# Query/key rotation in the local attention: one vector multiply per operand into a joint buffer, a reordered table, and the half swap moved into the Pool add

A Trainium2 kernel in raw Bass, reviewed for correctness before it was run.

## The reference

~~~python
import numpy as np
import jax
import jax.numpy as jnp
def _softmax(x, axis=-1):
    return jax.nn.softmax(x, axis=axis)
def _gelu(x):
    return jax.nn.gelu(x, approximate=True)
def _silu(x):
    return jax.nn.silu(x)
def _sigmoid(x):
    return jax.nn.sigmoid(x)
def _layernorm(x, axis=-1, eps=1e-05):
    m = jnp.mean(x, axis=axis, keepdims=True)
    v = jnp.var(x, axis=axis, keepdims=True)
    return (x - m) / jnp.sqrt(v + eps)
def _scatter_add(tgt, idx, src, axis=0):
    return tgt.at[idx].add(src)
def _segment_sum(src, seg, n):
    return jax.ops.segment_sum(src, seg, n)
kernel_name = 'mk_recurrent_d1_jaxref_r8_69c168'
def setup_inputs(seed: int=0):
    np.random.seed(seed)
    _w = jnp.asarray
    def _L0_attn_setup():
        import jax, jax.numpy as jnp
        import numpy as np
        DIM = 128
        HEADS = 16
        HEAD_DIM = DIM // HEADS
        B, S = (4, 512)
        key = jax.random.key(seed)
        ks = jax.random.split(key, 8)
        sc = 1.0 / np.sqrt(DIM)
        return {'x': jax.random.normal(ks[0], (B, S, DIM), dtype=jnp.float32), 'Wq': jax.random.normal(ks[1], (DIM, DIM), dtype=jnp.float32) * sc, 'Wk': jax.random.normal(ks[2], (DIM, DIM), dtype=jnp.float32) * sc, 'Wv': jax.random.normal(ks[3], (DIM, DIM), dtype=jnp.float32) * sc, 'Wp': jax.random.normal(ks[4], (DIM, DIM), dtype=jnp.float32) * sc, 'bp': jnp.zeros((DIM,), dtype=jnp.float32), 'conv_w': jax.random.normal(ks[5], (DIM, 3), dtype=jnp.float32) * (1.0 / np.sqrt(3.0)), 'conv_b': jnp.zeros((DIM,), dtype=jnp.float32)}
    _L0_attn_in = _L0_attn_setup()
    def _L0_ffn_setup():
        import jax, jax.numpy as jnp
        import numpy as np
        DIM = 128
        DEPTH = 6
        HEADS = 16
        DIM_HEAD = 64
        WINDOW = 32
        INNER = HEADS * DIM_HEAD
        DIM_INNER = int(DIM * 4 * 2 / 3)
        QK_SCALE = 8.0
        def shift_tokens(t):
            a, s = jnp.split(t, 2, -1)
            s = jnp.pad(s, ((0, 0), (1, 0), (0, 0)))[:, :-1]
            return jnp.concatenate([a, s], -1)
        def l2norm(t):
            return t / jnp.maximum(jnp.linalg.norm(t, axis=-1, keepdims=True), 1e-12)
        def rotate_half(x):
            x1, x2 = jnp.split(x, 2, -1)
            return jnp.concatenate([-x2, x1], -1)
        def rotary_tables(n):
            half = jnp.arange(0, DIM_HEAD, 2, dtype=jnp.float32)
            inv_freq = 1.0 / 10000.0 ** (half / DIM_HEAD)
            t = jnp.arange(n, dtype=jnp.float32)
            freqs = t[:, None] * inv_freq[None, :]
            freqs = jnp.concatenate([freqs, freqs], -1)
            base_scale = (half + 0.4 * DIM_HEAD) / (1.4 * DIM_HEAD)
            power = (t - n // 2) / (WINDOW // 2)
            scale = base_scale[None, :] ** power[:, None]
            scale = jnp.concatenate([scale, scale], -1)
            return (freqs, scale)
        def local_attention(q, k, v):
            b, h, n, d = q.shape
            w = WINDOW
            nw = n // w
            bq = q.reshape(b, h, nw, w, d)
            bk = k.reshape(b, h, nw, w, d)
            bv = v.reshape(b, h, nw, w, d)
            def look(t):
                p = jnp.pad(t, ((0, 0), (0, 0), (1, 0), (0, 0), (0, 0)))
                return jnp.concatenate([p[:, :, :nw], p[:, :, 1:]], axis=3)
            bk2, bv2 = (look(bk), look(bv))
            seq = jnp.arange(n).reshape(nw, w)
            seq_p = jnp.pad(seq, ((1, 0), (0, 0)), constant_values=-1)
            jt = jnp.concatenate([seq_p[:nw], seq_p[1:]], axis=1)
            it = seq[:, :, None]
            jb = jt[:, None, :]
            mask = (it < jb) | (it > jb + w) | (jb == -1)
            sim = jnp.einsum('bhwie,bhwje->bhwij', bq, bk2) * QK_SCALE
            sim = jnp.where(mask, -jnp.finfo(sim.dtype).max, sim)
            attn = jax.nn.softmax(sim, -1)
            out = jnp.einsum('bhwij,bhwje->bhwie', attn, bv2)
            return out.reshape(b, h, n, d)
        def attn_layer(x, Wqkv, qs, ksc, Wo):
            b, n, _ = x.shape
            qkv = x @ Wqkv
            q, k, v = jnp.split(qkv, 3, -1)
            sh = lambda t: t.reshape(b, n, HEADS, DIM_HEAD).transpose(0, 2, 1, 3)
            q, k, v = (sh(q), sh(k), sh(v))
            q = l2norm(q) * qs
            k = l2norm(k) * ksc
            freqs, scale = rotary_tables(n)
            cos, sin = (jnp.cos(freqs), jnp.sin(freqs))
            q = q * cos * scale + rotate_half(q) * sin * scale
            inv = 1.0 / scale
            k = k * cos * inv + rotate_half(k) * sin * inv
            out = local_attention(q, k, v)
            out = out.transpose(0, 2, 1, 3).reshape(b, n, INNER)
            return out @ Wo
        def ffn_layer(x, g, bln, W1, b1, W2, b2):
            mu = x.mean(-1, keepdims=True)
            var = ((x - mu) ** 2).mean(-1, keepdims=True)
            xn = (x - mu) / jnp.sqrt(var + 1e-05) * g + bln
            hg = xn @ W1 + b1
            a, gate = jnp.split(hg, 2, -1)
            return a * jax.nn.gelu(gate, approximate=False) @ W2 + b2
        key = jax.random.key(seed)
        ks = jax.random.split(key, 8)
        B, N = (2, 256)
        init = lambda k, shape: jax.random.normal(k, shape, jnp.float32) * 0.02
        return {'x': jax.random.normal(ks[0], (B, N, DIM), jnp.float32), 'Wqkv': init(ks[1], (DEPTH, DIM, 3 * INNER)), 'q_scale': jnp.ones((DEPTH, DIM_HEAD), jnp.float32), 'k_scale': jnp.ones((DEPTH, DIM_HEAD), jnp.float32), 'Wo': init(ks[2], (DEPTH, INNER, DIM)), 'ln_g': jnp.ones((DEPTH, DIM), jnp.float32), 'ln_b': jnp.zeros((DEPTH, DIM), jnp.float32), 'W1': init(ks[3], (DEPTH, DIM, 2 * DIM_INNER)), 'b1': jnp.zeros((DEPTH, 2 * DIM_INNER), jnp.float32), 'W2': init(ks[4], (DEPTH, DIM_INNER, DIM)), 'b2': jnp.zeros((DEPTH, DIM), jnp.float32)}
    _L0_ffn_in = _L0_ffn_setup()
    _d = {'L0_attn_x': _L0_attn_in['x'], 'L0_attn_Wq': _L0_attn_in['Wq'], 'L0_attn_Wk': _L0_attn_in['Wk'], 'L0_attn_Wv': _L0_attn_in['Wv'], 'L0_attn_Wp': _L0_attn_in['Wp'], 'L0_attn_bp': _L0_attn_in['bp'], 'L0_attn_conv_w': _L0_attn_in['conv_w'], 'L0_attn_conv_b': _L0_attn_in['conv_b'], 'L0_ffn_Wqkv': _L0_ffn_in['Wqkv'], 'L0_ffn_q_scale': _L0_ffn_in['q_scale'], 'L0_ffn_k_scale': _L0_ffn_in['k_scale'], 'L0_ffn_Wo': _L0_ffn_in['Wo'], 'L0_ffn_ln_g': _L0_ffn_in['ln_g'], 'L0_ffn_ln_b': _L0_ffn_in['ln_b'], 'L0_ffn_W1': _L0_ffn_in['W1'], 'L0_ffn_b1': _L0_ffn_in['b1'], 'L0_ffn_W2': _L0_ffn_in['W2'], 'L0_ffn_b2': _L0_ffn_in['b2']}
    _x0 = _d['L0_attn_x']
    _d['L0_attn_x'] = jax.random.normal(jax.random.fold_in(jax.random.key(seed), 1), (8, 256, 128), dtype=_x0.dtype)
    del _x0
    return _d
def reference(L0_attn_x, L0_attn_Wq, L0_attn_Wk, L0_attn_Wv, L0_attn_Wp, L0_attn_bp, L0_attn_conv_w, L0_attn_conv_b, L0_ffn_Wqkv, L0_ffn_q_scale, L0_ffn_k_scale, L0_ffn_Wo, L0_ffn_ln_g, L0_ffn_ln_b, L0_ffn_W1, L0_ffn_b1, L0_ffn_W2, L0_ffn_b2):
    def _L0_attn_ref(x, Wq, Wk, Wv, Wp, bp, conv_w, conv_b):
        import jax, jax.numpy as jnp
        import numpy as np
        DIM = 128
        HEADS = 16
        HEAD_DIM = DIM // HEADS
        B, S = (4, 512)
        b, s, d = x.shape
        def split_heads(t):
            return t.reshape(b, s, HEADS, HEAD_DIM).transpose(0, 2, 1, 3)
        q = split_heads(x @ Wq.T)
        k = split_heads(x @ Wk.T)
        v = split_heads(x @ Wv.T)
        q = jax.nn.elu(q) + 1.0
        k = jax.nn.elu(k) + 1.0
        kv_state = jnp.einsum('bhnd,bhne->bhde', k, v)
        k_state = k.sum(axis=2)
        attn_out = jnp.einsum('bhnd,bhde->bhne', q, kv_state)
        denom = jnp.maximum(jnp.einsum('bhnd,bhd->bhn', q, k_state), 1e-06)[..., None]
        attn_out = (attn_out / denom).transpose(0, 2, 1, 3).reshape(b, s, d)
        xp = jnp.pad(x, ((0, 0), (1, 1), (0, 0)))
        local = xp[:, :-2, :] * conv_w[:, 0] + xp[:, 1:-1, :] * conv_w[:, 1] + xp[:, 2:, :] * conv_w[:, 2] + conv_b
        return (attn_out + local) @ Wp.T + bp
    def _L0_ffn_ref(x, Wqkv, q_scale, k_scale, Wo, ln_g, ln_b, W1, b1, W2, b2):
        import jax, jax.numpy as jnp
        import numpy as np
        DIM = 128
        DEPTH = 6
        HEADS = 16
        DIM_HEAD = 64
        WINDOW = 32
        INNER = HEADS * DIM_HEAD
        DIM_INNER = int(DIM * 4 * 2 / 3)
        QK_SCALE = 8.0
        def shift_tokens(t):
            a, s = jnp.split(t, 2, -1)
            s = jnp.pad(s, ((0, 0), (1, 0), (0, 0)))[:, :-1]
            return jnp.concatenate([a, s], -1)
        def l2norm(t):
            return t / jnp.maximum(jnp.linalg.norm(t, axis=-1, keepdims=True), 1e-12)
        def rotate_half(x):
            x1, x2 = jnp.split(x, 2, -1)
            return jnp.concatenate([-x2, x1], -1)
        def rotary_tables(n):
            half = jnp.arange(0, DIM_HEAD, 2, dtype=jnp.float32)
            inv_freq = 1.0 / 10000.0 ** (half / DIM_HEAD)
            t = jnp.arange(n, dtype=jnp.float32)
            freqs = t[:, None] * inv_freq[None, :]
            freqs = jnp.concatenate([freqs, freqs], -1)
            base_scale = (half + 0.4 * DIM_HEAD) / (1.4 * DIM_HEAD)
            power = (t - n // 2) / (WINDOW // 2)
            scale = base_scale[None, :] ** power[:, None]
            scale = jnp.concatenate([scale, scale], -1)
            return (freqs, scale)
        def local_attention(q, k, v):
            b, h, n, d = q.shape
            w = WINDOW
            nw = n // w
            bq = q.reshape(b, h, nw, w, d)
            bk = k.reshape(b, h, nw, w, d)
            bv = v.reshape(b, h, nw, w, d)
            def look(t):
                p = jnp.pad(t, ((0, 0), (0, 0), (1, 0), (0, 0), (0, 0)))
                return jnp.concatenate([p[:, :, :nw], p[:, :, 1:]], axis=3)
            bk2, bv2 = (look(bk), look(bv))
            seq = jnp.arange(n).reshape(nw, w)
            seq_p = jnp.pad(seq, ((1, 0), (0, 0)), constant_values=-1)
            jt = jnp.concatenate([seq_p[:nw], seq_p[1:]], axis=1)
            it = seq[:, :, None]
            jb = jt[:, None, :]
            mask = (it < jb) | (it > jb + w) | (jb == -1)
            sim = jnp.einsum('bhwie,bhwje->bhwij', bq, bk2) * QK_SCALE
            sim = jnp.where(mask, -jnp.finfo(sim.dtype).max, sim)
            attn = jax.nn.softmax(sim, -1)
            out = jnp.einsum('bhwij,bhwje->bhwie', attn, bv2)
            return out.reshape(b, h, n, d)
        def attn_layer(x, Wqkv, qs, ksc, Wo):
            b, n, _ = x.shape
            qkv = x @ Wqkv
            q, k, v = jnp.split(qkv, 3, -1)
            sh = lambda t: t.reshape(b, n, HEADS, DIM_HEAD).transpose(0, 2, 1, 3)
            q, k, v = (sh(q), sh(k), sh(v))
            q = l2norm(q) * qs
            k = l2norm(k) * ksc
            freqs, scale = rotary_tables(n)
            cos, sin = (jnp.cos(freqs), jnp.sin(freqs))
            q = q * cos * scale + rotate_half(q) * sin * scale
            inv = 1.0 / scale
            k = k * cos * inv + rotate_half(k) * sin * inv
            out = local_attention(q, k, v)
            out = out.transpose(0, 2, 1, 3).reshape(b, n, INNER)
            return out @ Wo
        def ffn_layer(x, g, bln, W1, b1, W2, b2):
            mu = x.mean(-1, keepdims=True)
            var = ((x - mu) ** 2).mean(-1, keepdims=True)
            xn = (x - mu) / jnp.sqrt(var + 1e-05) * g + bln
            hg = xn @ W1 + b1
            a, gate = jnp.split(hg, 2, -1)
            return a * jax.nn.gelu(gate, approximate=False) @ W2 + b2
        for i in range(DEPTH):
            x = attn_layer(shift_tokens(x), Wqkv[i], q_scale[i], k_scale[i], Wo[i]) + x
            x = ffn_layer(shift_tokens(x), ln_g[i], ln_b[i], W1[i], b1[i], W2[i], b2[i]) + x
        return x
    x = L0_attn_x
    xn = _layernorm(x, axis=-1)
    s = _L0_attn_ref(xn, L0_attn_Wq, L0_attn_Wk, L0_attn_Wv, L0_attn_Wp, L0_attn_bp, L0_attn_conv_w, L0_attn_conv_b)
    g = _silu(_L0_ffn_ref(xn, L0_ffn_Wqkv, L0_ffn_q_scale, L0_ffn_k_scale, L0_ffn_Wo, L0_ffn_ln_g, L0_ffn_ln_b, L0_ffn_W1, L0_ffn_b1, L0_ffn_W2, L0_ffn_b2))
    x = x + s * g
    return x
_drawn_inputs = setup_inputs
def setup_inputs(seed=0):
    import zlib
    import numpy as np
    out = dict(_drawn_inputs(seed))
    spreads = {'L0_attn_bp': (0.0, 0.1),
     'L0_attn_conv_b': (0.0, 0.1),
     'L0_ffn_q_scale': (1.0, 0.6),
     'L0_ffn_k_scale': (1.0, 0.6),
     'L0_ffn_ln_g': (1.0, 0.6),
     'L0_ffn_ln_b': (0.0, 0.8),
     'L0_ffn_b1': (0.0, 0.8),
     'L0_ffn_b2': (0.0, 0.1)}
    factors = {'L0_attn_Wq': 6.454, 'L0_attn_Wk': 3.438, 'L0_ffn_W1': 3.175, 'L0_ffn_W2': 3.13}
    for name, (base, spread) in spreads.items():
        noise = np.random.default_rng([zlib.crc32(name.encode()), seed]).standard_normal(out[name].shape)
        drawn = base * np.exp(spread * noise) if base else spread * noise
        out[name] = jnp.asarray(drawn.astype(out[name].dtype))
    for name, factor in factors.items():
        out[name] = (out[name] * factor).astype(out[name].dtype)
    return out
~~~

## The kernel before

This version passed the check below.

Parts that the change does not touch are left out, as marked.

~~~python
from contextlib import ExitStack
import numpy as np
import concourse.bass as bass
from concourse import mybir
F32 = mybir.dt.float32
F32R = mybir.dt.float32r
BF16 = mybir.dt.bfloat16
ALU = mybir.AluOpType
ACT = mybir.ActivationFunctionType
AX = mybir.AxisListType.X
P = 128
BATCHES, TOKENS, DIM = 8, 256, 128
DEPTH, HEADS, HEAD, WINDOW = 6, 16, 64, 32
INNER = HEADS * HEAD
FF = DIM * 4 * 2 // 3
QK_SCALE = 8.0
ALL = BATCHES * TOKENS
TILES = TOKENS // P
OCTET = 8 * HEAD
PAIRS = OCTET // P
CHUNKS = INNER // P
UNITS = 4
STEPS = DEPTH * BATCHES
LAG = 3
SLICES = 8
SLICE = 3 * INNER // SLICES
FF_ROWS = [min(P, FF - P * i) for i in range((FF + P - 1) // P)]
FF_N = len(FF_ROWS)
MASKED = -1.0e30
SQ_SCALE = 2.0 ** 16
LN_EPS = 1e-5
LINEAR_HEAD = DIM // HEADS
PRE_DVE = ["var", "newton_a", "newton_b", "rstd", "xn", "keep", "q_neg", "k_neg", "v_copy",
           "conv_mid", "conv_left", "conv_right", "q_feat", "k_feat", "kv_state", "k_state", "den",
           "den_inv", "attn", "mix"]
PRE_ACT = ["ln", "rsqrt", "q_exp", "k_exp"]
PRE_PE = ["qkv", "state", "read", "out"]
def build(nc, x, wq, wk, wv, wp, bp, conv_w, conv_b, wqkv, q_scale, k_scale, wo, ln_g, ln_b, w1, b1, w2, b2,
          rotary, masks, eye, head_block, out):
    with ExitStack() as ctx:
        def sb(name, shape, dt=F32):
            return ctx.enter_context(nc.sbuf_tensor(name, shape, dt))
        def bank(name):
            return ctx.enter_context(nc.psum_tensor(name, [P, 512], F32))
        def sem(name):
            return ctx.enter_context(nc.semaphore(name))
# ... lines 47 to 52 left out
        wo_sb = sb("wo_sb", [P, CHUNKS, DIM])
        w1_sb = sb("w1_sb", [P, 2 * FF])
        w2_sb = sb("w2_sb", [P, FF_N, DIM])
        b1_sb = sb("b1_sb", [P, 2 * FF_N])
        b2_sb = sb("b2_sb", [P, 1])
        ln_sb = sb("ln_sb", [P, 2])
        table = sb("table", [P, DEPTH * 4 * TILES * HEAD])
        ident = sb("ident", [P, P])
        ident_b = sb("ident_b", [P, P], BF16)
        mask_b = sb("mask_b", [P, TILES, 512], BF16)
        mean_w = sb("mean_w", [P, P])
        xs_hi = sb("xs_hi", [P, TOKENS], F32R)
        xs_lo = sb("xs_lo", [P, TOKENS], F32R)
        squares = sb("squares", [P, 2, 2 * OCTET])
        ssq = sb("ssq", [P, 2, 16])
        ssq_c = sb("ssq_c", [P, 2, 16])
        ssq_ln = sb("ssq_ln", [P, 2, 16])
        rn_0 = sb("rn_0", [P, 2, 16])
        rn_a = sb("rn_a", [P, 2, 16])
        rn_b = sb("rn_b", [P, 2, 16])
        rnorm = sb("rnorm", [P, 2, 16])
        qk = sb("qk", [P, 2, 2, OCTET])
        qk_rot = sb("qk_rot", [P, 2, 2, OCTET])
        q_t = sb("q_t", [P, 2, OCTET])
        k_t = sb("k_t", [P, 2, PAIRS, WINDOW + TOKENS])
        prob = sb("prob", [P, 2, OCTET])
        p_bd = sb("p_bd", [P, 2, PAIRS * 4, 2, WINDOW])
        row_max = sb("row_max", [P, 2, 8])
        row_sum = sb("row_sum", [P, 2, 8])
        row_inv = sb("row_inv", [P, 2, 8])
        v_own = sb("v_own", [P, UNITS, OCTET])
        v_back = sb("v_back", [P, UNITS, OCTET])
        attn_t = sb("attn_t", [P, CHUNKS, TOKENS])
        x_mid = sb("x_mid", [P, 2 * TOKENS])
        xs = sb("xs", [P, TOKENS])
        xc = sb("xc", [P, TOKENS])
        lnt = sb("lnt", [P, 6, TOKENS])
        xn = sb("xn", [P, TOKENS])
        ff_a = sb("ff_a", [P, FF_N, TOKENS])
        ff_g = sb("ff_g", [P, FF_N, TOKENS])
        pre = qk_rot[:].rearrange("p a b c -> p (a b c)")
        wqt, wkvt, wpt = attn_t[:, 0, 0:P], attn_t[:, 1, :], attn_t[:, 2, 0:P]
        bp_sb, conv_sb, convb_sb = attn_t[:, 3, 0:1], attn_t[:, 3, 1:4], attn_t[:, 3, 4:5]
        block_sb = attn_t[:, 4, 0:P]
        ones = attn_t[:, 5, 0:P]
        qsc = attn_t[:, 6:8, :].rearrange("p a b -> p (a b)")
        ksc = prob[:, 0, 0:DEPTH * HEAD]
        rot_sb = squares[:, 0, 0:4 * TILES * HEAD]
        mask_f = qk[:, 0].rearrange("p a b -> p (a b)")
        ps_q, ps_k, ps_v, ps_qs, ps_tk, ps_po, ps_a, ps_f = (
            bank(n) for n in ("ps_q", "ps_k", "ps_v", "ps_qs", "ps_tk", "ps_po", "ps_a", "ps_f"))
        x_loaded, consts_loaded, raw_loaded, out_stored = sem("x_loaded"), sem("consts_loaded"), sem("raw_loaded"), sem("out_stored")
        wo_loaded, w1_loaded, w2_loaded, ln_loaded = (sem("wo_loaded_0"), sem("wo_loaded_1")), sem("w1_loaded"), sem("w2_loaded"), sem("ln_loaded")
        v_shifted = [sem(f"v_shifted_{j}") for j in range(UNITS)]
        memset_done, zeros_ready = sem("memset_done"), sem("zeros_ready")
        consts_ready, table_ready, w_split, w_rounded = sem("consts_ready"), sem("table_ready"), sem("w_split"), sem("w_rounded")
        pre_mean, pre_centered, pre_squared, pre_var = (
            sem(n) for n in ("pre_mean", "pre_centered", "pre_squared", "pre_var"))
        pre_pe, pre_act, pre_dve = sem("pre_pe"), sem("pre_act"), sem("pre_dve")
        pool_passed = sem("pool_passed")
        x_ready, xs_rounded, xs_ready = sem("x_ready"), sem("xs_rounded"), sem("xs_ready")
        q_done, k_done, v_done = sem("q_done"), sem("k_done"), sem("v_done")
        tq_done, tk_done, pt_done, s_done, o_done = sem("tq_done"), sem("tk_done"), sem("pt_done"), sem("s_done"), sem("o_done")
        wo_half_done, wo_done, mean_done, var_done, ff1_done, ff2_done = sem("wo_half_done"), sem("wo_done"), sem("mean_done"), sem("var_done"), sem("ff1_done"), sem("ff2_done")
        q_squared, k_squared, v_copied, q_turned, k_turned, p_turned, exp_done, attn_copied = (
            sem(n) for n in ("q_squared", "k_squared", "v_copied", "q_turned", "k_turned", "p_turned", "exp_done", "attn_copied"))
        ssq_logged, rn_started, ln_squared, ln_logged, ln_started, ff1_copied, gelu_done, silu_exp = (
            sem(n) for n in ("ssq_logged", "rn_started", "ln_squared", "ln_logged", "ln_started", "ff1_copied", "gelu_done", "silu_exp"))
        q_scaled, k_scaled, ssq_done, ssq_clamped, rn_step, rnorm_done = (
            sem(n) for n in ("q_scaled", "k_scaled", "ssq_done", "ssq_clamped", "rn_step", "rnorm_done"))
# ... lines 123 to 127 left out
        def live(u):
            return not isinstance(u, int) or 0 <= u < UNITS * STEPS
        def live_batch(m):
            return not isinstance(m, int) or 0 <= m < STEPS
        def wait(eng, s, value):
            if not isinstance(value, int) or value > 0:
                eng.wait_ge(s, value)
        def columns(m):
            if isinstance(m, int):
                return slice(m % BATCHES * TOKENS, m % BATCHES * TOKENS + TOKENS)
            return bass.ds(m % BATCHES * TOKENS, TOKENS)
        def span(start, size):
            return slice(start, start + size) if isinstance(start, int) else bass.ds(start, size)
        def iterations(eng, body, last_layer_differs=False):
            for n in range(LAG):
# ... lines 143 to 164 left out
        def _(sp):
# ... lines 166 to 184 left out
            def load_wo(l, h):
                wait(sp, (wo_half_done, wo_done)[h], BATCHES * l)
                cols = slice(h * CHUNKS // 2 * DIM, (h + 1) * CHUNKS // 2 * DIM)
                sp.dma_start(wo_sb[:].rearrange("p c d -> p (c d)")[:, cols],
                             (wo[l] if isinstance(l, int) else layer_of(wo, l))[:, cols]).then_inc(wo_loaded[h], 16)
            def load_ln(l):
                wait(sp, xn_ready, BATCHES * l)
# ... lines 192 to 236 left out
                with sp.Fori(3, BATCHES) as b:
                    body(l * BATCHES + b)
            n = (DEPTH - 1) * BATCHES
            body(n, 0, DEPTH - 1, slices=False)
            body(n + 1, 1, DEPTH - 1, slices=False)
            body(n + 2, 2, DEPTH - 1, slices=False)
            with sp.Fori(n + 3, STEPS) as n:
                body(n, slices=False)
            for b in range(BATCHES):
                wait(sp, final, b + 1)
                sp.dma_start(out[:, columns(b)], s_out[:, columns(b)]).then_inc(out_stored, 16)
            sp.wait_ge(out_stored, 16 * BATCHES)
        @block.gpsimd
        def _(pool):
            nc.gpsimd.memset(p_bd[:], 0.0)
            nc.gpsimd.memset(k_t[:, :, :, 0:WINDOW], 0.0)
            nc.gpsimd.memset(v_back[0:WINDOW, 0:UNITS:2, :], 0.0)
            nc.gpsimd.memset(ff_a[:], 0.0)
            nc.gpsimd.memset(ff_g[:], 0.0).then_inc(zeros_ready, 1)
            pool.wait_ge(consts_loaded, 16 * 13)
            for l in range(DEPTH):
                for i in range(4):
                    sc = (qsc if i < 2 else ksc)[:, HEAD * l:HEAD * l + HEAD]
                    sc = sc.rearrange("p (a c) -> p a c", a=2)
                    if i % 2:
                        sc = sc[:, ::-1, :]
                    at = (4 * l + i) * TILES * HEAD
                    for t in range(TILES):
                        last = nc.gpsimd.tensor_tensor(
                            table[:, at + HEAD * t:at + HEAD * t + HEAD].rearrange("p (a c) -> p a c", a=2),
                            rot_sb[:, (TILES * i + t) * HEAD:(TILES * i + t + 1) * HEAD].rearrange("p (a c) -> p a c", a=2),
                            sc, ALU.mult)
            last.then_inc(table_ready, 1)
            def passed():
                nc.gpsimd.sem_inc(pool_passed, 1)
            def split_slice(k):
                raw = w_raw[:, span(k % 2 * SLICE, SLICE)]
                to = span(k % (2 * SLICES) * SLICE, SLICE)
                pool.wait_ge(raw_loaded, k * 16 + 16)
                passed()
                nc.gpsimd.tensor_copy(w_hi[:, to], raw).then_inc(w_rounded, 1)
                pool.wait_ge(w_rounded, k + 1)
                passed()
                nc.gpsimd.tensor_tensor(w_lo[:, to], raw, w_hi[:, to].bitcast(F32), ALU.subtract).then_inc(w_split, 1)
            for k in range(SLICES):
                split_slice(k)
            def heads(t):
                return t.rearrange("p (h d) -> p h d", d=HEAD)
            def add_halves(u, s):
                for i, scaled, added in ((0, q_scaled, q_added), (1, k_scaled, k_added)):
                    pool.wait_ge(scaled, u + 1)
                    nc.gpsimd.tensor_tensor(qk[:, s, i, :], qk[:, s, i, :], qk_rot[:, s, i, :],
                                            ALU.add).then_inc(added, 1)
            def normalise(u, s):
                pool.wait_ge(rnorm_done, u + 1)
                for i, added, normed in ((0, q_added, q_normed), (1, k_added, k_normed)):
                    pool.wait_ge(added, u + 1)
                    nc.gpsimd.tensor_tensor(heads(qk[:, s, i, :]), heads(qk[:, s, i, :]),
                                            rnorm[:, s, 8 * i:8 * i + 8].unsqueeze(2).to_broadcast([P, 8, HEAD]),
                                            ALU.mult).then_inc(normed, 1)
            def divide(u, s):
                pool.wait_ge(inv_done, u + 1)
                nc.gpsimd.tensor_tensor(heads(prob[:, s, :]), heads(prob[:, s, :]),
                                        row_inv[:, s, :].unsqueeze(2).to_broadcast([P, 8, HEAD]),
                                        ALU.mult).then_inc(p_normed, 1)
            def ff_gate(m):
                pool.wait_ge(gelu_done, m + 1)
                nc.gpsimd.tensor_tensor(ff_a[:], ff_a[:], ff_g[:], ALU.mult).then_inc(ff_mixed, 1)
            def body(n, last_layer=False):
                split = n < (DEPTH - 1) * BATCHES if isinstance(n, int) else not last_layer
                for j in range(UNITS):
                    u = UNITS * n + j
                    if live(u - 2):
                        divide(u - 2, j % 2)
# ... lines 311 to 321 left out
        def _(pe):
            def mm(o, lhs, rhs, start, stop, **kw):
                return nc.tensor.matmul(o, lhs, rhs, start=start, stop=stop, **kw)
            pe.wait_ge(x_loaded, 16 * BATCHES)
            pe.wait_ge(consts_ready, 1)
# ... lines 327 to 329 left out
            def pre_var_of(b):
                pe.wait_ge(pre_squared, b + 1)
                mm(ps_k[:, 0:TOKENS], mean_w[:], pre[:, 512:768], True, True).then_inc(pre_var, 1)
            pre_mean_of(0)
            pre_var_of(0)
            with pe.Fori(0, BATCHES) as b:
# ... lines 336 to 340 left out
                for t in range(TILES):
                    last = mm(ps_tk[:, 256 * t:256 * t + 256], pre[:, P * t:P * t + P], wkvt, True, True)
                last.then_inc(pre_pe, 1)
                dve("k_feat")
                kf = pre[:, 1024:1280]
# ... lines 346 to 348 left out
                for t in range(TILES):
                    last = mm(ps_v[:, P:2 * P], kf[:, P * t:P * t + P], ones, t == 0, t == TILES - 1)
                last.then_inc(pre_pe, 1)
                pre_mean_of(b + 1)
                dve("k_state")
# ... lines 354 to 359 left out
            def turn_qk(u, i, s):
# ... lines 361 to 363 left out
                for c in range(PAIRS):
                    last = nc.tensor.transpose(ps[:, P * c:P * c + P], qk[:, s, i, P * c:P * c + P], ident[:])
                last.then_inc(done, 1)
            def turn_p(u, s):
                wait(pe, attn_copied, u)
                pe.wait_ge(p_normed, u + 1)
                for c in range(PAIRS):
                    last = nc.tensor.transpose(ps_po[:, P * c:P * c + P], prob[:, s, P * c:P * c + P], ident[:])
                last.then_inc(pt_done, 1)
            def project(n, j, i, ps, free, done):
                u = UNITS * n + j
                octet, tile = j // 2, j % 2
# ... lines 376 to 382 left out
                mm(ps[:], xs_hi[:, toks], w_lo[:, cols], False, False)
                mm(ps[:], xs_lo[:, toks], w_hi[:, cols], False, True).then_inc(done, 1)
            def scores(u, j, s):
                octet, tile = j // 2, j % 2
# ... lines 387 to 389 left out
                for c in range(PAIRS):
                    for half in range(2):
                        g = 2 * c + half
                        for odd in range(2):
                            w = 2 * half + odd
                            for head in range(2):
                                rows = slice(64 * head, 64 * head + 64)
                                at = 64 * odd + WINDOW * head
                                last = mm(ps_qs[at:at + WINDOW, 64 * g:64 * g + 64],
                                          q_t[rows, s, P * c + WINDOW * w:P * c + WINDOW * w + WINDOW],
                                          k_t[rows, octet, c, WINDOW * (4 * tile + w):WINDOW * (4 * tile + w) + 64],
                                          False, True, skip_group_check=True)
                last.then_inc(s_done, 1)
            def values(u, n, j, s):
                pe.wait_ge(p_turned, u + 1)
                pe.wait_ge(v_shifted[j], (n + 1) * (32 if j % 2 else 16))
                for c in range(PAIRS):
                    for odd in range(2):
                        for head in range(2):
# ... lines 409 to 411 left out
                            last = mm(o, v[:, j, 64 * (2 * c + head):64 * (2 * c + head) + 64],
                                      p_bd[:, s, 4 * c + 2 * odd + head].rearrange("p a b -> p (a b)"), True, True,
                                      skip_group_check=True)
                last.then_inc(o_done, 1)
            def out_projection(m, h):
                if h == 0:
# ... lines 418 to 420 left out
                for c in range(CHUNKS // 2):
                    c += h * CHUNKS // 2
                    last = mm(ps_a[:, 0:TOKENS], wo_sb[:, c, :], attn_t[:, c, :], c == 0, c == CHUNKS - 1)
                last.then_inc((wo_half_done, wo_done)[h], 1)
            def ln_mean(m):
                pe.wait_ge(xs_shifted, 2 * m + 2)
# ... lines 427 to 442 left out
            def ff_down(m):
# ... lines 444 to 447 left out
                for i, rows in enumerate(FF_ROWS):
                    last = mm(ps_f[:, 0:TOKENS], w2_sb[0:rows, i, :], ff_a[0:rows, i, :], i == 0, i == FF_N - 1)
                last.then_inc(ff2_done, 1)
            def body(n):
                for j in range(UNITS):
# ... lines 453 to 484 left out
        def _(act):
# ... lines 486 to 489 left out
            def pre_square(b):
                act.wait_ge(pre_centered, b + 1)
                nc.scalar.activation(pre[:, 512:768], pre[:, 256:512], ACT.Square).then_inc(pre_squared, 1)
            pre_square(0)
            with act.Fori(0, BATCHES) as b:
# ... lines 495 to 502 left out
                dve("q_neg")
                nc.scalar.activation(pre[:, 1536:1792], pre[:, 1536:1792], ACT.Exp).then_inc(pre_act, 1)
                dve("k_neg")
                nc.scalar.activation(pre[:, 1792:2048], pre[:, 1792:2048], ACT.Exp).then_inc(pre_act, 1)
                pre_square(b + 1)
                linear_out(b)
# ... lines 509 to 527 left out
            def keep_p(u, s):
                wait(act, o_done, u - 1)
                act.wait_ge(pt_done, u + 1)
                for h in range(2):
                    rows = slice(64 * h, 64 * h + 64)
                    last = copy(p_bd[rows, s, :, h, :], ps_po[rows, :].rearrange("p (g q) -> p g q", q=WINDOW))
                last.then_inc(p_turned, 1)
            def start_norms(u, s):
                act.wait_ge(ssq_clamped, u + 1)
# ... lines 537 to 610 left out
        def _(dve):
            V = nc.vector
# ... lines 613 to 618 left out
            V.tensor_copy(ident_b[:], ident[:])
            V.tensor_copy(mask_b[:].rearrange("p a b -> p (a b)"), mask_f).then_inc(consts_ready, 1)
            dve.wait_ge(x_loaded, 16 * BATCHES)
            def pre_center(b):
                dve.wait_ge(pre_mean, b + 1)
                V.tensor_tensor(pre[:, 256:512], x_in[:, columns(b)], ps_q[:, 0:TOKENS], ALU.subtract).then_inc(pre_centered, 1)
            pre_center(0)
            with dve.Fori(0, BATCHES) as b:
# ... lines 627 to 645 left out
                step("newton_a", V.scalar_tensor_tensor(out=lnt[:, 2, :], in0=var, scalar=-0.5, in1=r0,
                                                        op0=ALU.mult, op1=ALU.mult))
                own("newton_a")
                step("newton_b", V.tensor_tensor(lnt[:, 5, :], lnt[:, 2, :], r0, ALU.mult))
                own("newton_b")
                step("rstd", V.scalar_tensor_tensor(out=lnt[:, 2, :], in0=lnt[:, 5, :], scalar=1.5, in1=r0,
                                                    op0=ALU.add, op1=ALU.mult))
                own("rstd")
                step("xn", V.tensor_tensor(xn_b, xc_b, lnt[:, 2, :], ALU.mult))
                own("xn")
                step("keep", V.tensor_copy(x_run[:, columns(b)], xn_b))
# ... lines 657 to 660 left out
                mix = lnt[:, 2, :]
                step("conv_mid", V.tensor_scalar(mix, xn_b, conv_sb[:, 1:2], convb_sb, ALU.mult, ALU.add))
                own("conv_mid")
                step("conv_left", V.scalar_tensor_tensor(out=mix[:, 1:TOKENS], in0=xn_b[:, 0:TOKENS - 1],
                                                         scalar=conv_sb[:, 0:1], in1=mix[:, 1:TOKENS],
                                                         op0=ALU.mult, op1=ALU.add))
                own("conv_left")
                step("conv_right", V.scalar_tensor_tensor(out=mix[:, 0:TOKENS - 1], in0=xn_b[:, 1:TOKENS],
                                                          scalar=conv_sb[:, 2:3], in1=mix[:, 0:TOKENS - 1],
                                                          op0=ALU.mult, op1=ALU.add))
                act("q_exp")
                step("q_feat", V.scalar_tensor_tensor(out=q_f, in0=ps_qs[:, 0:TOKENS], scalar=0.0, in1=q_e,
                                                      op0=ALU.max, op1=ALU.add))
                act("k_exp")
                step("k_feat", V.scalar_tensor_tensor(out=tiled(k_f), in0=kv[:, :, 0:P], scalar=0.0, in1=tiled(k_e),
                                                      op0=ALU.max, op1=ALU.add))
                pe("state")
                step("kv_state", V.tensor_tensor(lnt[:, 0, 0:P], ps_v[:, 0:P], block_sb, ALU.mult))
                step("k_state", V.tensor_tensor(lnt[:, 1, 0:P], ps_v[:, P:2 * P], block_sb, ALU.mult))
                pre_center(b + 1)
                pe("read")
                step("den", V.tensor_scalar(lnt[:, 3, :], ps_a[:, TOKENS:2 * TOKENS], 1e-6, None, ALU.max))
                own("den")
                step("den_inv", V.reciprocal(lnt[:, 4, :], lnt[:, 3, :]))
                own("den_inv")
                step("attn", V.tensor_tensor(lnt[:, 3, :], ps_a[:, 0:TOKENS], lnt[:, 4, :], ALU.mult))
                own("attn")
                own("conv_right")
                step("mix", V.tensor_tensor(lnt[:, 5, :], lnt[:, 3, :], mix, ALU.add))
                own("mix")
            V.sem_inc(x_ready, BATCHES)
            def heads(t):
                return t.rearrange("p (h d) -> p h d", d=HEAD)
            def halves(t):
                return t.rearrange("p (h a c) -> p h a c", a=2, c=HEAD // 2)
            def round_x(n):
                dve.wait_ge(x_ready, n + 1)
                wait(dve, v_done, UNITS * n)
                b = n % BATCHES * TOKENS
                low, high = slice(0, TOKENS), slice(1, TOKENS)
                V.tensor_copy(xs_hi[0:64, low], x_run[0:64, span(b, TOKENS)])
                V.tensor_copy(xs_hi[64:P, high], x_run[64:P, span(b, TOKENS - 1)]).then_inc(xs_rounded, 1)
                dve.wait_ge(xs_rounded, n + 1)
                V.tensor_tensor(xs_lo[0:64, low], x_run[0:64, span(b, TOKENS)], xs_hi[0:64, low].bitcast(F32), ALU.subtract)
                V.tensor_tensor(xs_lo[64:P, high], x_run[64:P, span(b, TOKENS - 1)],
                                xs_hi[64:P, high].bitcast(F32), ALU.subtract).then_inc(xs_ready, 1)
            def rotate(n, j):
                u = UNITS * n + j
                s = j % 2
                tile = j % 2
                wait(dve, tk_done, u - 1)
                for i, ps, done, scaled, added in ((0, ps_q, q_done, q_scaled, q_added),
                                                   (1, ps_k, k_done, k_scaled, k_added)):
                    wait(dve, added, u - 1)
                    dve.wait_ge(done, u + 1)
                    at = n // BATCHES * (4 * TILES * HEAD) + (2 * i * TILES + tile) * HEAD
                    cos = table[:, span(at, HEAD)]
                    sin = table[:, span(at + TILES * HEAD, HEAD)]
                    V.tensor_tensor(heads(qk[:, s, i, :]), heads(ps[:]),
                                    cos.unsqueeze(1).to_broadcast([P, 8, HEAD]), ALU.mult)
                    V.tensor_tensor(halves(qk_rot[:, s, i, :]), halves(ps[:])[:, :, ::-1, :],
                                    sin.rearrange("p (a c) -> p a c", a=2).unsqueeze(1).to_broadcast([P, 8, 2, HEAD // 2]),
                                    ALU.mult).then_inc(scaled, 1)
            def sum_squares(u, i, s):
                dve.wait_ge((q_squared, k_squared)[i], u + 1)
                V.tensor_reduce(ssq[:, s, 8 * i:8 * i + 8], heads(squares[:, s, OCTET * i:OCTET * i + OCTET]), AX,
                                ALU.add).then_inc(ssq_done, 1)
            def clamp(u, s):
                dve.wait_ge(ssq_done, 2 * u + 2)
                V.tensor_scalar(ssq_c[:, s, :], ssq[:, s, :], 1e-24, SQ_SCALE, ALU.max, ALU.mult).then_inc(ssq_clamped, 1)
            def newton_1(u, s):
                dve.wait_ge(rn_started, u + 1)
                V.scalar_tensor_tensor(out=rn_a[:, s, :], in0=ssq_c[:, s, :], scalar=-0.5, in1=rn_0[:, s, :],
                                       op0=ALU.mult, op1=ALU.mult).then_inc(rn_step, 1)
            def newton_2(u, s):
                dve.wait_ge(rn_step, 2 * u + 1)
                V.tensor_tensor(rn_b[:, s, :], rn_a[:, s, :], rn_0[:, s, :], ALU.mult).then_inc(rn_step, 1)
            def newton_3(u, s):
                dve.wait_ge(rn_step, 2 * u + 2)
                wait(dve, k_normed, u - 1)
                V.scalar_tensor_tensor(out=rnorm[:, s, :], in0=rn_b[:, s, :], scalar=1.5, in1=rn_0[:, s, :],
                                       op0=ALU.add, op1=ALU.mult).then_inc(rnorm_done, 1)
            def find_max(u, s):
                dve.wait_ge(s_done, u + 1)
                V.tensor_reduce(row_max[:, s, :], heads(ps_qs[:]), AX, ALU.max).then_inc(max_done, 1)
            def less_max(u, s):
                dve.wait_ge(max_done, u + 1)
                wait(dve, pt_done, u - 1)
                V.tensor_tensor(heads(prob[:, s, :]), heads(ps_qs[:]),
                                row_max[:, s, :].unsqueeze(2).to_broadcast([P, 8, HEAD]),
                                ALU.subtract).then_inc(sub_done, 1)
            def sums(u, s):
                dve.wait_ge(exp_done, u + 1)
                V.tensor_reduce(row_sum[:, s, :], heads(prob[:, s, :]), AX, ALU.add).then_inc(sum_done, 1)
                dve.wait_ge(sum_done, u + 1)
                wait(dve, p_normed, u - 1)
                V.reciprocal(row_inv[:, s, :], row_sum[:, s, :]).then_inc(inv_done, 1)
            def after_attention(m):
                dve.wait_ge(wo_done, m + 1)
                b = m % BATCHES * TOKENS
                V.tensor_tensor(xs[0:64, :], x_run[0:64, span(b, TOKENS)], ps_a[0:64, 0:TOKENS],
                                ALU.add).then_inc(xs_shifted, 1)
                V.tensor_tensor(xs[64:P, 1:TOKENS], x_run[64:P, span(b, TOKENS - 1)], ps_a[64:P, 0:TOKENS - 1],
                                ALU.add).then_inc(xs_shifted, 1)
            def keep_mid(m):
                V.tensor_tensor(x_mid[:, span(m % 2 * TOKENS, TOKENS)], x_run[:, columns(m)],
                                ps_a[:, 0:TOKENS], ALU.add).then_inc(mid_done, 1)
            def ln_center(m):
                dve.wait_ge(mean_done, m + 1)
                dve.wait_ge(xs_shifted, 2 * m + 2)
                V.tensor_tensor(xc[:], xs[:], ps_a[:, TOKENS:2 * TOKENS], ALU.subtract).then_inc(centered, 1)
            def ln_var(m):
                dve.wait_ge(var_done, m + 1)
                V.tensor_scalar(lnt[:, 1, :], ps_f[:, 0:TOKENS], LN_EPS, -0.5, ALU.add, ALU.mult).then_inc(var_ready, 1)
            def ln_refine(m):
                dve.wait_ge(ln_started, m + 1)
                r0 = lnt[:, 3, :]
                V.tensor_tensor(lnt[:, 4, :], lnt[:, 1, :], r0, ALU.mult).then_inc(ln_step, 1)
                V.tensor_tensor(xc[:], xc[:], r0, ALU.mult).then_inc(ln_step, 1)
                dve.wait_ge(ln_step, 4 * m + 1)
                V.tensor_tensor(lnt[:, 5, :], lnt[:, 4, :], r0, ALU.mult).then_inc(ln_step, 1)
            def ln_normalise(m):
                dve.wait_ge(ln_step, 4 * m + 3)
                V.scalar_tensor_tensor(out=lnt[:, 4, :], in0=lnt[:, 5, :], scalar=1.5, in1=xc[:],
                                       op0=ALU.add, op1=ALU.mult).then_inc(ln_step, 1)
            def ln_scale(m):
                dve.wait_ge(ln_step, 4 * m + 4)
                wait(dve, ff1_done, FF_N * m)
                dve.wait_ge(ln_loaded, m // BATCHES * 32 + 32)
                V.tensor_scalar(xn[:], lnt[:, 4, :], ln_sb[:, 0:1], ln_sb[:, 1:2], ALU.mult, ALU.add).then_inc(xn_ready, 1)
            def after_ff(m):
                dve.wait_ge(ff2_done, m + 1)
                dve.wait_ge(w2_loaded, m // BATCHES * 32 + 32)
                V.scalar_tensor_tensor(out=x_run[:, columns(m)], in0=ps_f[:, 0:TOKENS], scalar=b2_sb[:, 0:1],
                                       in1=x_mid[:, span(m % 2 * TOKENS, TOKENS)], op0=ALU.add, op1=ALU.add).then_inc(x_ready, 1)
            def silu(b):
                c = columns(b)
                e = silu_e[:, c]
                dve.wait_ge(silu_exp, b + 1)
                V.tensor_scalar(e, e, 1.0, None, ALU.add).then_inc(final_step, 1)
                dve.wait_ge(final_step, 4 * b + 1)
                V.reciprocal(e, e).then_inc(final_step, 1)
                dve.wait_ge(final_step, 4 * b + 2)
                V.tensor_tensor(e, e, x_run[:, c], ALU.mult).then_inc(final_step, 1)
                dve.wait_ge(final_step, 4 * b + 3)
                V.tensor_tensor(e, e, s_out[:, c], ALU.mult).then_inc(final_step, 1)
                dve.wait_ge(final_step, 4 * b + 4)
                V.tensor_tensor(s_out[:, c], e, x_in[:, c], ALU.add).then_inc(final, 1)
            def body(n):
                for j in range(UNITS):
# ... lines 811 to 848 left out
                    if j == 1 and live_batch(n - 2):
                        ln_normalise(n - 2)
                    for b in silu_at(n, j):
                        silu(b)
            round_x(0)
            dve.wait_ge(zeros_ready, 1)
            dve.wait_ge(table_ready, 1)
            iterations(dve, body)
def rotary_tables():
    f = np.float32
    half = np.arange(0, HEAD, 2, dtype=f)
    inv_freq = f(1.0) / np.power(f(10000.0), half / f(HEAD))
    t = np.arange(TOKENS, dtype=f)
    freqs = t[:, None] * inv_freq[None, :]
    base = (half + f(0.4 * HEAD)) / f(1.4 * HEAD)
    power = (t - f(TOKENS // 2)) / f(WINDOW // 2)
    scale = np.power(base[None, :], power[:, None])
    cos, sin = np.cos(freqs), np.sin(freqs)
    both = []
    for sc in (scale, f(1.0) / scale):
        both.append(np.concatenate([cos * sc, cos * sc], -1))
        both.append(np.concatenate([-sin * sc, sin * sc], -1))
    tab = np.stack(both) * f(SQ_SCALE ** 0.5)
    return np.ascontiguousarray(tab.reshape(4, TILES, P, HEAD).transpose(2, 0, 1, 3).reshape(P, -1).astype(f))
def score_masks():
    q = np.arange(WINDOW)[:, None]
    k = np.arange(WINDOW)[None, :]
    seen = np.concatenate([k >= q, k <= q], 1)
    m = np.where(seen, 0.0, MASKED)[None, None, :, None, None, None, :]
    m = np.broadcast_to(m, (2, 2, WINDOW, TILES, PAIRS, 2, 2 * WINDOW)).copy()
    m[0, :, :, 0, :, 0, 0:WINDOW] = MASKED
    return m.reshape(P, TILES * 512).astype(np.float32)
def kernel(**inputs):
    import concourse.bacc as bacc
    from concourse.bass_utils import run_bass_kernel_spmd
    a = {k.replace("L0_", ""): np.asarray(v) for k, v in inputs.items()}
    def turned(w):
        return np.ascontiguousarray(w.T)
    b1 = np.zeros((DEPTH, P, 2 * FF_N), np.float32)
    w2 = np.zeros((DEPTH, P, FF_N, DIM), np.float32)
    for i, rows in enumerate(FF_ROWS):
        b1[:, 0:rows, i] = a["ffn_b1"][:, P * i:P * i + rows]
        b1[:, 0:rows, FF_N + i] = a["ffn_b1"][:, FF + P * i:FF + P * i + rows]
        w2[:, 0:rows, i] = a["ffn_W2"][:, P * i:P * i + rows]
    arrays = {
        "x": turned(a["attn_x"].reshape(ALL, DIM)),
        "wq": turned(a["attn_Wq"]), "wk": turned(a["attn_Wk"]), "wv": turned(a["attn_Wv"]), "wp": turned(a["attn_Wp"]),
        "bp": a["attn_bp"].reshape(DIM, 1), "conv_w": a["attn_conv_w"], "conv_b": a["attn_conv_b"].reshape(DIM, 1),
        "wqkv": a["ffn_Wqkv"].reshape(DEPTH, DIM, SLICES, SLICE).transpose(0, 2, 1, 3).reshape(DEPTH * SLICES, DIM, SLICE),
        "q_scale": a["ffn_q_scale"].reshape(-1), "k_scale": a["ffn_k_scale"].reshape(-1),
        "wo": a["ffn_Wo"].reshape(DEPTH, CHUNKS, P, DIM).transpose(0, 2, 1, 3).reshape(DEPTH, P, CHUNKS * DIM),
        "ln_g": a["ffn_ln_g"].reshape(DEPTH, DIM, 1), "ln_b": a["ffn_ln_b"].reshape(DEPTH, DIM, 1),
        "w1": a["ffn_W1"], "b1": b1, "w2": w2.reshape(DEPTH, P, FF_N * DIM), "b2": a["ffn_b2"].reshape(DEPTH, DIM, 1),
        "rotary": rotary_tables(), "masks": score_masks(), "eye": np.eye(P, dtype=np.float32),
        "head_block": np.kron(np.eye(HEADS), np.ones((LINEAR_HEAD, LINEAR_HEAD))).astype(np.float32),
    }
    arrays = {k: np.ascontiguousarray(v) for k, v in arrays.items()}
    nc = bacc.Bacc("TRN2", target_bir_lowering=False, num_devices=1)
    aps = [nc.dram_tensor("in_" + k, v.shape, mybir.dt.from_np(v.dtype), kind="ExternalInput").ap()
           for k, v in arrays.items()]
    out = nc.dram_tensor("out", (P, ALL), F32, kind="ExternalOutput").ap()
    build(nc, *aps, out)
    r = run_bass_kernel_spmd(nc, [{"in_" + k: v for k, v in arrays.items()}], core_ids=[0])
    y = np.asarray(r.results[0]["out"])
    return np.ascontiguousarray(y.T).reshape(BATCHES, TOKENS, DIM)
~~~

## The change

The rotation needs each projected head times a cosine row and, with its halves swapped, times a signed sine row. The change places `qk` and `qk_rot` side by side in `qk_parts`, stores cosine and sine rows adjacently in `table`, and lets one VectorE `tensor_tensor` write both products from a single PSUM operand. The half swap moves to the Pool add, which reads the sine product through a reversed half axis, so the sine signs in the host table are exchanged. The table setup also drops from 48 small Pool multiplies to 12 larger ones.

~~~diff
--- before.py
+++ after.py
@@ -70,10 +70,10 @@
         rn_0 = sb("rn_0", [P, 2, 16])
         rn_a = sb("rn_a", [P, 2, 16])
         rn_b = sb("rn_b", [P, 2, 16])
         rnorm = sb("rnorm", [P, 2, 16])
-        qk = sb("qk", [P, 2, 2, OCTET])
-        qk_rot = sb("qk_rot", [P, 2, 2, OCTET])
+        qk_parts = sb("qk_parts", [P, 2, 2, 2, OCTET])
+        qk, qk_rot = qk_parts[:, :, :, 0, :], qk_parts[:, :, :, 1, :]
         q_t = sb("q_t", [P, 2, OCTET])
         k_t = sb("k_t", [P, 2, PAIRS, WINDOW + TOKENS])
         prob = sb("prob", [P, 2, OCTET])
         p_bd = sb("p_bd", [P, 2, PAIRS * 4, 2, WINDOW])
@@ -89,17 +89,17 @@
         lnt = sb("lnt", [P, 6, TOKENS])
         xn = sb("xn", [P, TOKENS])
         ff_a = sb("ff_a", [P, FF_N, TOKENS])
         ff_g = sb("ff_g", [P, FF_N, TOKENS])
-        pre = qk_rot[:].rearrange("p a b c -> p (a b c)")
+        pre = qk_parts[:, 1].rearrange("p a b c -> p (a b c)")
         wqt, wkvt, wpt = attn_t[:, 0, 0:P], attn_t[:, 1, :], attn_t[:, 2, 0:P]
         bp_sb, conv_sb, convb_sb = attn_t[:, 3, 0:1], attn_t[:, 3, 1:4], attn_t[:, 3, 4:5]
         block_sb = attn_t[:, 4, 0:P]
         ones = attn_t[:, 5, 0:P]
         qsc = attn_t[:, 6:8, :].rearrange("p a b -> p (a b)")
         ksc = prob[:, 0, 0:DEPTH * HEAD]
         rot_sb = squares[:, 0, 0:4 * TILES * HEAD]
-        mask_f = qk[:, 0].rearrange("p a b -> p (a b)")
+        mask_f = qk_parts[:, 0, 0].rearrange("p a b -> p (a b)")
         ps_q, ps_k, ps_v, ps_qs, ps_tk, ps_po, ps_a, ps_f = (
             bank(n) for n in ("ps_q", "ps_k", "ps_v", "ps_qs", "ps_tk", "ps_po", "ps_a", "ps_f"))
         x_loaded, consts_loaded, raw_loaded, out_stored = sem("x_loaded"), sem("consts_loaded"), sem("raw_loaded"), sem("out_stored")
         wo_loaded, w1_loaded, w2_loaded, ln_loaded = (sem("wo_loaded_0"), sem("wo_loaded_1")), sem("w1_loaded"), sem("w2_loaded"), sem("ln_loaded")
@@ -254,19 +254,15 @@
             nc.gpsimd.memset(ff_a[:], 0.0)
             nc.gpsimd.memset(ff_g[:], 0.0).then_inc(zeros_ready, 1)
             pool.wait_ge(consts_loaded, 16 * 13)
             for l in range(DEPTH):
-                for i in range(4):
-                    sc = (qsc if i < 2 else ksc)[:, HEAD * l:HEAD * l + HEAD]
-                    sc = sc.rearrange("p (a c) -> p a c", a=2)
-                    if i % 2:
-                        sc = sc[:, ::-1, :]
-                    at = (4 * l + i) * TILES * HEAD
-                    for t in range(TILES):
-                        last = nc.gpsimd.tensor_tensor(
-                            table[:, at + HEAD * t:at + HEAD * t + HEAD].rearrange("p (a c) -> p a c", a=2),
-                            rot_sb[:, (TILES * i + t) * HEAD:(TILES * i + t + 1) * HEAD].rearrange("p (a c) -> p a c", a=2),
-                            sc, ALU.mult)
+                for i in range(2):
+                    sc = (qsc, ksc)[i][:, HEAD * l:HEAD * l + HEAD]
+                    at = (2 * l + i) * 2 * TILES * HEAD
+                    last = nc.gpsimd.tensor_tensor(
+                        table[:, at:at + 2 * TILES * HEAD].rearrange("p (a c) -> p a c", c=HEAD),
+                        rot_sb[:, 2 * i * TILES * HEAD:2 * (i + 1) * TILES * HEAD].rearrange("p (a c) -> p a c", c=HEAD),
+                        sc.unsqueeze(1).to_broadcast([P, 2 * TILES, HEAD]), ALU.mult)
             last.then_inc(table_ready, 1)
             def passed():
                 nc.gpsimd.sem_inc(pool_passed, 1)
             def split_slice(k):
@@ -284,10 +280,11 @@
                 return t.rearrange("p (h d) -> p h d", d=HEAD)
             def add_halves(u, s):
                 for i, scaled, added in ((0, q_scaled, q_added), (1, k_scaled, k_added)):
                     pool.wait_ge(scaled, u + 1)
-                    nc.gpsimd.tensor_tensor(qk[:, s, i, :], qk[:, s, i, :], qk_rot[:, s, i, :],
-                                            ALU.add).then_inc(added, 1)
+                    turned = qk[:, s, i, :].rearrange("p (h a c) -> p h a c", a=2, c=HEAD // 2)
+                    other = qk_rot[:, s, i, :].rearrange("p (h a c) -> p h a c", a=2, c=HEAD // 2)[:, :, ::-1, :]
+                    nc.gpsimd.tensor_tensor(turned, turned, other, ALU.add).then_inc(added, 1)
             def normalise(u, s):
                 pool.wait_ge(rnorm_done, u + 1)
                 for i, added, normed in ((0, q_added, q_normed), (1, k_added, k_normed)):
                     pool.wait_ge(added, u + 1)
@@ -690,10 +687,8 @@
                 own("mix")
             V.sem_inc(x_ready, BATCHES)
             def heads(t):
                 return t.rearrange("p (h d) -> p h d", d=HEAD)
-            def halves(t):
-                return t.rearrange("p (h a c) -> p h a c", a=2, c=HEAD // 2)
             def round_x(n):
                 dve.wait_ge(x_ready, n + 1)
                 wait(dve, v_done, UNITS * n)
                 b = n % BATCHES * TOKENS
@@ -712,16 +707,13 @@
                 for i, ps, done, scaled, added in ((0, ps_q, q_done, q_scaled, q_added),
                                                    (1, ps_k, k_done, k_scaled, k_added)):
                     wait(dve, added, u - 1)
                     dve.wait_ge(done, u + 1)
-                    at = n // BATCHES * (4 * TILES * HEAD) + (2 * i * TILES + tile) * HEAD
-                    cos = table[:, span(at, HEAD)]
-                    sin = table[:, span(at + TILES * HEAD, HEAD)]
-                    V.tensor_tensor(heads(qk[:, s, i, :]), heads(ps[:]),
-                                    cos.unsqueeze(1).to_broadcast([P, 8, HEAD]), ALU.mult)
-                    V.tensor_tensor(halves(qk_rot[:, s, i, :]), halves(ps[:])[:, :, ::-1, :],
-                                    sin.rearrange("p (a c) -> p a c", a=2).unsqueeze(1).to_broadcast([P, 8, 2, HEAD // 2]),
-                                    ALU.mult).then_inc(scaled, 1)
+                    at = n // BATCHES * (4 * TILES * HEAD) + (i * TILES + tile) * 2 * HEAD
+                    pair = table[:, span(at, 2 * HEAD)].rearrange("p (a d) -> p a d", d=HEAD)
+                    V.tensor_tensor(qk_parts[:, s, i].rearrange("p a (h d) -> p a h d", d=HEAD),
+                                    heads(ps[:]).unsqueeze(1).to_broadcast([P, 2, 8, HEAD]),
+                                    pair.unsqueeze(2).to_broadcast([P, 2, 8, HEAD]), ALU.mult).then_inc(scaled, 1)
             def sum_squares(u, i, s):
                 dve.wait_ge((q_squared, k_squared)[i], u + 1)
                 V.tensor_reduce(ssq[:, s, 8 * i:8 * i + 8], heads(squares[:, s, OCTET * i:OCTET * i + OCTET]), AX,
                                 ALU.add).then_inc(ssq_done, 1)
@@ -866,11 +858,11 @@
     cos, sin = np.cos(freqs), np.sin(freqs)
     both = []
     for sc in (scale, f(1.0) / scale):
         both.append(np.concatenate([cos * sc, cos * sc], -1))
-        both.append(np.concatenate([-sin * sc, sin * sc], -1))
+        both.append(np.concatenate([sin * sc, -sin * sc], -1))
     tab = np.stack(both) * f(SQ_SCALE ** 0.5)
-    return np.ascontiguousarray(tab.reshape(4, TILES, P, HEAD).transpose(2, 0, 1, 3).reshape(P, -1).astype(f))
+    return np.ascontiguousarray(tab.reshape(2, 2, TILES, P, HEAD).transpose(3, 0, 2, 1, 4).reshape(P, -1).astype(f))
 def score_masks():
     q = np.arange(WINDOW)[:, None]
     k = np.arange(WINDOW)[None, :]
     seen = np.concatenate([k >= q, k <= q], 1)
~~~

## The check

The check is the build for the chip, then a run in the instruction-level simulator with its race detector on. The run must end, and the outputs must be finite and agree with the reference within bounds. The ways it can end:

A. it passes
B. a data race: two accesses to the same memory (SBUF, PSUM or DRAM) that nothing orders, a PSUM bank conflict among them
C. a semaphore race: a wait that different increments can meet, or an increment or clear that is not ordered with a wait and can change what the wait sees
D. deadlock or hang: instructions wait on each other for ever, whether the build finds the cycle, the simulator stops, or the run times out
E. NaN or inf turns up in an output or on the way
F. wrong values: finite, but they differ from the reference by more than the check allows
G. a read of memory that was never written or still holds another tile's data, or an access out of bounds
H. the build refuses the kernel: no space, an operand or instruction that the hardware rules do not allow, or a check of the builder such as low-precision accumulation
I. the chip stops the program with an error

## The review, before the run

**Table layout.** The host stacks [cos q, sin q, cos k, sin k].
- `reshape(2, 2, TILES, P, HEAD).transpose(3, 0, 2, 1, 4)` gives [P, i, tile, part, HEAD], so a row sits at ((i·2 + tile)·2 + part)·64.
- Pool writes 256 columns at `(2 * l + i) * 2 * TILES * HEAD`, which is 512·l + 256·i. It reads `rot_sb` at 256·i, in the same inner order.
- `rotate` reads 128 columns at 512·layer + (2i + tile)·128. The largest start is 2560 + 384 = 2944, ending at 3072, exactly the table's width.

**Rotation algebra.** The new `qk_rot[d]` is `ps[d]`·sin·scale·qs[d], positive in the first half and negative in the second.
- The add takes `[:, :, ::-1, :]`. For d < 32 it adds −ps[d+32]·sin·scale·qs[d+32], and for d ≥ 32 it adds +ps[d−32]·sin·scale·qs[d−32].
- `rotate_half` requires exactly this, because sin and scale repeat over the halves.
- The learned scale now meets its own column, so removing the old `sc[:, ::-1, :]` is right. The products are the same as before.

**Operand shapes.** All three VectorE operands are [P, 2, 8, 64].
- The output is `qk_parts[:, s, i]` split by head, PSUM is broadcast over the part axis, and the table pair is broadcast over heads.
- That is three free dimensions, as the old `halves(...)` multiply had. Only one tensor input is in PSUM, and it stays inside one 512-column bank.
- The Pool add also has three free dimensions. Pool already took a reversed axis in the old table build.
- The Pool add writes in place with the same pattern as its first input. The reversed operand is separate memory.

**Aliases, the place that deserves the least trust.**
- `mask_f` is `qk_parts[:, 0, 0]`: 2·512 = 1024 contiguous columns. `pre` is `qk_parts[:, 1]`: 2048 contiguous columns. They are disjoint, and every `pre[:, a:b]` offset keeps its meaning.
- `pre` now shares storage with `qk` for s = 1 as well as `qk_rot` for s = 1. Both are first written by `rotate` at u = 1.
- Formerly pre[0:1024] was overwritten at u = 0 and pre[1024:2048] at u = 1. Now all of it is overwritten at u = 1.
- VectorE has by then passed q_done ≥ 1 and k_done ≥ 1, so the accepted ordering against the PE and ScalarE preamble, including the trailing `pre_square(b + 1)`, still holds.
- Pool and PE touch `qk` at s = 1 only after `scaled` and `normed` of u = 1.
- `mask_f` is read by VectorE's copy into `mask_b`, whose `consts_ready` increment PE awaits before the projection whose `q_done` the u = 0 `rotate` waits for before it overwrites it.

**Reuse of a slot.** `rotate` at u writes both parts after `wait(dve, tk_done, u - 1)` and `wait(dve, added, u - 1)`.
- The transposes and the Pool add of u − 2 are therefore finished before the write.
- Each [s, i] block is 1024 contiguous columns, so q and k accesses do not overlap.

**Semaphores.** `q_scaled` and `k_scaled` still rise once per unit, now from the single multiply that writes both products. `added` rises once per add. `table_ready` rises once, on the last of the 12 Pool multiplies. No wait value changed, so no cycle is added.

**PSUM.** VectorE's use of `ps_q` and `ps_k` is still announced by the same `scaled` increment, attached to its instruction that reads them. Bank ordering against ScalarE and PE is as before.

**Space and initialisation.** `qk_parts` takes 4096 fp32 per partition, the same as the two old buffers. The multiply fills all 1024 columns before the add reads them. `rot_sb`, `qsc` and `ksc` are read only before `table_ready`, which VectorE awaits before the first unit.

**API use.** `qk` is now a sliced access pattern rather than a tensor. It is only sliced further, as `attn_t` views already were. A register-based `span` followed by `rearrange`, `unsqueeze` and `to_broadcast` was already used for the old sine operand.

Chances: A 93%, B 2%, C 0.5%, D 0.5%, E 0.5%, F 1.5%, G 0.5%, H 1%, I 0.5%.
Forecast: A.

## The result

The version passed the check. It also gave the right result on a Trainium2 chip.

## Which parts matter

Each of these was run through the same check:

- the change without its part at lines 288 to 289 (from `nc.gpsimd.tensor_tensor(qk[:, s, i, :], qk[:, s, i, :], qk_rot[:, s, i`) of the kernel before: gave wrong values ("output 0 (8, 256, 128): relative error 8.087e-02 (under 2e-2 is asked for); farthest at (0, 102, 114): 8.814684867858887 for 3.3859481811523438")

## Why

**Half swap, sine signs and learned scale.** These have to agree, and they do.
- The sine row is now `np.concatenate([sin * sc, -sin * sc], -1)`, and it multiplies an unswapped head.
- For column 0 of a head, the add reads `qk_rot` column 32 through `[:, :, ::-1, :]`. That column holds −ps[32]·sin·scale·qs[32].
- For column 32 it reads column 0, which holds +ps[0]·sin·scale·qs[0]. This is the reference's `rotate_half` after the multiply by `qs`.
- Each scale meets its own column, so dropping `sc[:, ::-1, :]` is correct. Keeping that reversal would have put qs[32] on column 0; not run.

One run decides the point. With the Pool add left unreversed and the rest of the change in place, the check reported "relative error 8.087e-02 (under 2e-2 is asked for)". Without the swap each column is multiplied by cos plus or minus sin, and the halves never mix.

**Table.** The host order, Pool's write at `(2 * l + i) * 2 * TILES * HEAD` and the read at `(i * TILES + tile) * 2 * HEAD` must name the same row.
- Layer 5, k, tile 1 gives 5·512 + 3·128 = 2944. A 128-column read from there ends at 3072, the table's width.
- The four rows under one Pool multiply share one scale row, so the broadcast over `2 * TILES` does not depend on their order.
- Leaving the old `transpose(2, 0, 1, 3)` would have paired, for tile 0, the cosine row with tile 1's cosine row, and for tile 1 the two sine rows; not run.

**Order between VectorE and Pool.** One multiply now writes both products and carries `.then_inc(scaled, 1)`. Pool waits `pool.wait_ge(scaled, u + 1)` before the add. The count per unit is unchanged, so no other wait had to move. The increment also covers every read of that PSUM bank by `rotate`, since there is now only one.

**Reuse of a slot.** Unit u writes block [s, i] after `wait(dve, tk_done, u - 1)` and `wait(dve, added, u - 1)`. These cover the transposes and the add of unit u − 2, the last user of that s. Each block is 1024 contiguous columns, so the q and k blocks stay apart.

**Preamble aliases.** `pre` is now `qk_parts[:, 1]`, still 2048 contiguous columns, and `mask_f` is the 1024 columns of `qk_parts[:, 0, 0]`.
- The first `rotate` to touch `pre` is at u = 1. Before, its first half was overwritten already at u = 0, so that half now has more slack.
- Keeping `pre` as a flattened `qk_rot` would have merged axes that are no longer adjacent, because a `qk` block now lies between its 512-column runs; not run.

**Operands.** The three VectorE patterns are all [P, 2, 8, 64], and only `ps` lies in PSUM. This respects the limit in the Trainium skill's "PSUM — Partial Sum Buffer" of one PSUM tensor input per VectorE instruction.

**Not settled.** Only the half swap was tested by leaving a part out. The other points rest on the printed lines and on a pass with the race detector on. Lines left out hold part of the ordering, such as the ScalarE squares of the unscaled projections and the PE waits before the first projection.

## On a chip

The version also gave the right result on a Trainium2 chip; that one report does not rule out a fault that depends on timing. It does not say how often the kernel was run there, and nothing shown measures the speed of the merged multiply or of the reversed Pool read.

## The review in hindsight

The review was right. The deciding step was the column algebra: "For d < 32 it adds −ps[d+32]·sin·scale·qs[d+32], and for d ≥ 32 it adds +ps[d−32]·sin·scale·qs[d−32]". It checked the swap, the exchanged signs and the removed scale reversal together. The run with the unreversed add confirms that the swap there is needed.

The alias step was also sound. It worked out that `pre` is now first overwritten at u = 1, where its first half used to go at u = 0, so the ordering accepted before still suffices.

There is one small gap. Under reuse of a slot, the review names the transposes and the Pool add as users of unit u − 2 but not Pool's in-place `normalise`. The transposes read what it writes; how the PE waits for it stands in lines left out, which the change does not touch, so the conclusion stands.

## What to carry to other kernels

When a permutation moves from one operand to a later step, follow one column of each half through every factor: the table's sign, the learned scale and the place of the swap. Moving only some of them can give finite wrong values; here the error with the unreversed add was about four times the bound. When two buffers are merged into one with interleaved axes, recompute every alias as a column range and the first unit that overwrites it.
